# A change to a kernel

A Trainium2 kernel in raw Bass. Each change is traced through the code before it is run; then its result is given, and at the end why.

## The inputs

The reference program's inputs, by name, type and shape:

~~~text
x: float32 [2, 1024, 256]
ctx_1024: float32 [2, 154, 256]
mask_BxS2_bf1: bool [2, 154]
mask_Bx1xSxS2_bk1: bool [2, 1, 1024, 154]
g_xattn: float32 [4]
g_ffn: float32 [4]
L0_xattn_Wq: float32 [256, 256]
L0_xattn_Wk: float32 [256, 256]
L0_xattn_Wv: float32 [256, 256]
L0_xattn_Wo: float32 [256, 256]
L0_ffn_router_w: float32 [8, 256]
L0_ffn_w1: float32 [8, 256, 1024]
L0_ffn_w2: float32 [8, 1024, 256]
L1_xattn_Wq: float32 [256, 256]
L1_xattn_bq: float32 [256]
L1_xattn_Wkv: float32 [256, 512]
L1_xattn_bkv: float32 [512]
L1_xattn_Wo: float32 [256, 256]
L1_xattn_bo: float32 [256]
L1_ffn_g1: float32 [256]
L1_ffn_w_qkv: float32 [256, 768]
L1_ffn_w_o: float32 [256, 256]
L1_ffn_g2: float32 [256]
L1_ffn_w_router: float32 [256, 8]
L1_ffn_w1: float32 [8, 256, 512]
L1_ffn_w2: float32 [8, 512, 256]
L2_ffn_router_w: float32 [8, 256]
L2_ffn_w1: float32 [8, 256, 1024]
L2_ffn_w2: float32 [8, 1024, 256]
L3_xattn_Wq: float32 [256, 256]
L3_xattn_bq: float32 [256]
L3_xattn_Wk: float32 [256, 256]
L3_xattn_bk: float32 [256]
L3_xattn_Wv: float32 [256, 256]
L3_xattn_bv: float32 [256]
L3_xattn_Wo: float32 [256, 256]
L3_xattn_bo: float32 [256]
L3_ffn_W1: float32 [4, 256, 1024]
L3_ffn_b1: float32 [4, 1024]
L3_ffn_W2: float32 [4, 1024, 256]
L3_ffn_b2: float32 [4, 256]
L3_ffn_Wg: float32 [256, 4]
L3_ffn_bg: float32 [4]
~~~

## The kernel

This version passes the check below. Parts that the changes do not touch are left out, as marked.

~~~python
from contextlib import ExitStack
import numpy as np
import concourse.bass as bass
from concourse import mybir
ALU = mybir.AluOpType
ACT = mybir.ActivationFunctionType
F32 = mybir.dt.float32
BF16 = mybir.dt.bfloat16
I32 = mybir.dt.int32
U8 = mybir.dt.uint8
AX_X = mybir.AxisListType.X
P = 128
B = 2
S = 1024
# ... lines 15 to 20 left out
NT = T // P
TPB = S // P
# ... lines 23 to 36 left out
        self.n_exp, self.ks, self.n_tiles, self.stride = n_exp, ks, n_tiles, stride
# ... lines 38 to 44 left out
    def next(self):
        self.total += 1
        return self.total + self.earlier
    def turn(self, i, per):
        self.first, self.earlier, self.per = self.total, i * per, per
# ... lines 50 to 94 left out
def build(nc, a, out):
# ... lines 96 to 103 left out
    def at(sem, n):
        return begun[sem] + n
    def advance(*grown):
        for sem, n in grown:
            begun[sem] += n
    dve_step = semaphore("dve_step")
    chosen = semaphore("chosen")
    cleared = semaphore("cleared")
    counted = semaphore("counted")
# ... lines 113 to 117 left out
    exps_made = semaphore("exps_made")
# ... lines 119 to 121 left out
    kept_made = semaphore("kept_made")
    loaded = semaphore("loaded")
    logits = semaphore("logits")
# ... lines 125 to 127 left out
    pe_out = semaphore("pe_out")
# ... lines 129 to 155 left out
    tables_in = semaphore("tables_in")
    member = semaphore("member")
    membership_kept = semaphore("membership_kept")
    placed = semaphore("placed")
    place_out = semaphore("place_out")
# ... lines 161 to 188 left out
    def sbuf(name, shape, dt=F32):
        named[name] = named.get(name, 0) + 1
        return nc.sbuf_tensor(name + (str(named[name]) if named[name] > 1 else ""), shape, dt)
    with ctx:
        ps = ctx.enter_context(nc.psum_tensor("banks", [P, 8, 512], F32))
# ... lines 194 to 210 left out
        def prepare():
            with ExitStack() as own:
                def tmp(name, shape, dt=F32):
                    return own.enter_context(sbuf(name, shape, dt))
# ... lines 215 to 262 left out
            advance((loaded, 16 * 8), (x_loaded, 16), (pe_out, 3), (cst, 1), (cleared, 1), (filled, 16 * -(-SLOT_TILES // NT)))
        def normalise(src, dst, mean, eps, gcol=None, also=None):
            with nc.Block() as block:
                @block.vector
                def _(dve):
# ... lines 268 to 276 left out
                    if mean:
                        nc.vector.tensor_scalar(nrm[:, 0, :], mv[:, :, 1], eps, None, ALU.add).then_inc(dve_step, 1)
                        dve.wait_ge(dve_step, at(dve_step, step.next()))
                    else:
                        nc.vector.tensor_tensor(nrm[:, 1, :], mv[:, :, 0], mv[:, :, 0], ALU.mult).then_inc(dve_step, 1)
                        dve.wait_ge(dve_step, at(dve_step, step.next()))
                        nc.vector.scalar_tensor_tensor(nrm[:, 0, :], mv[:, :, 1], eps, nrm[:, 1, :], ALU.add, ALU.add).then_inc(dve_step, 1)
# ... lines 284 to 295 left out
                    advance((dve_step, step.total))
# ... lines 297 to 321 left out
            advance((var_ready, 1), (std_ready, 1), (row_ready, NT), (pe_out, NT // 2), (evac, NT // 2))
        def load_weights(pairs, meanwhile=None):
# ... lines 324 to 334 left out
            advance((loaded, 16 * len(pairs)))
        def transpose_weights(pairs):
# ... lines 337 to 348 left out
                def _(act):
                    for n, (dst, src) in enumerate(pairs):
                        for ki in range(KD):
                            act.wait_ge(pe_out, at(pe_out, 2 * n + ki + 1))
                            nc.scalar.copy(dst[:, ki, :], ps[:, (n % 4) * 2 + ki, 0:D]).then_inc(evac, 1)
# ... lines 354 to 360 stand in the diff
                    flat = CT[:, :, :, :].rearrange("p k b l -> p k (b l)")
                    for ch in range(ch_n):
                        if ch >= 2:
                            pe.wait_ge(evac, at(evac, ch - 1))
                        for bank, w, bias in ((ch % 2, wkA, bkA), (2 + ch % 2, wkB, bkB)):
# ... lines 366 to 388 left out
                def _(dve):
                    step = Steps()
                    for ch in range(ch_n):
                        dve.wait_ge(pe_out, at(pe_out, ch + 1))
                        src = ps[:, ch % 2, 0:B * L].rearrange("p (b l) -> p b l", b=B)
                        if cosk is not None:
# ... lines 395 to 400 left out
                            nc.vector.tensor_tensor(kr[:, 0], kr[:, 0], kr[:, 1], ALU.add).then_inc(dve_step, 1)
# ... lines 402 to 415 left out
                    advance((dve_step, step.total))
            advance((pe_out, ch_n), (evac, ch_n), (v_out, 2 * B))
        def attention0():
            with ExitStack() as own:
                def tmp(name, shape, dt=F32):
                    return own.enter_context(sbuf(name, shape, dt))
# ... lines 422 to 425 left out
                with ExitStack() as own2:
                    R = [own2.enter_context(sbuf(f"a0r{i}", [P, KD, D], F32)) for i in range(4)]
# ... lines 428 to 431 left out
                keys_values(KB, VM, VT, 8, hm8, float(D) ** -0.5, wk, wv)
# ... lines 433 to 449 left out
                advance((pe_out, 8))
# ... lines 451 to 459 left out
                for b in range(B):
                    with nc.Block() as block:
# ... lines 462 to 484 left out
                        def _(dve):
# ... lines 486 to 502 left out
                            advance((dve_step, step.total))
# ... lines 504 to 513 left out
                        def _(act):
                            for u, rows, m, hh in units:
                                act.wait_ge(max_ready, at(max_ready, u + 1))
                                nc.scalar.activation(EX[0:rows, u, :].rearrange("p (n q) -> p n q", n=2), ps[0:rows, 2 * (u % 2):2 * (u % 2) + 2, :],
                                                         ACT.Exp, bias=nm[0:rows, u:u + 1], accum_out=sm[0:rows, u:u + 1]).then_inc(probs, 1)
                    advance((scores_made, H + NG), (max_ready, H + NG), (probs, H + NG), (v_scaled, 1), (pv, 8), (sums_copied, 8),
                            *((s_, 256) for s_ in heads_stored))
                project_out(wo, None, tg[:, 0:1])
        def route(mode, n_exp, wr, gate, plan, bias=None, capacity=None):
            R = n_exp * NT
            ks, n_tiles = plan.ks, plan.n_tiles
            with ExitStack() as own:
                def tmp(name, shape, dt=F32):
                    return own.enter_context(sbuf("r_" + name, shape, dt))
                pr = tmp("pr", [P, n_exp, NT])
                w = tmp("w", [P, n_exp, NT])
                oh = [tmp(f"oh{i}", [P, n_exp, NT]) for i in range(2)]
                m = tmp("m", [P, 8, NT])
                ohT = [tmp(f"ohT{i}", [P, P]) for i in range(2)]
# ... lines 533 to 539 stand in the diff
                firstof, earlier, sameexp, before, through, first_tile, tile_rows, spare = plan.tables
                begun_tiles = tmp("begun_tiles", [P, SLOT_TILES])
                place = tmp("place", [P, 2, NT])
                def bc(v):
                    return v.unsqueeze(1).broadcast_to([P, n_exp, NT])
                def by_tile(v):
                    return v.rearrange("p e c -> p c e")
                with nc.Block() as block:
                    @block.tensor
                    def _(pe):
# ... lines 550 to 557 left out
                        if mode == "first":
                            pe.wait_ge(tables_in, at(tables_in, 128))
                            for i in range(2):
                                pe.wait_ge(chosen, at(chosen, i + 1))
                                nc.tensor.transpose(ps[:, 1 + i, 0:P], oh[i][:, :, :].rearrange("p e c -> p (e c)"), ident[:, :]).then_inc(pe_out, 1)
                            for i in range(2):
                                pe.wait_ge(counted, at(counted, i + 1))
                                nc.tensor.matmul(ps[:, 3 + i, 0:1], earlier[:, :], cs[i][:, P - 1:P], start=True, stop=True).then_inc(pe_out, 1)
                            for i in range(2):
                                pe.wait_ge(kept_made, at(kept_made, i + 1))
                                nc.tensor.transpose(ps[:, 5 + i, 0:P], keep[i][:, :], ident[:, :]).then_inc(pe_out, 1)
                        if mode == "best":
# ... lines 570 to 579 stand in the diff
                        if mode == "top2" or mode == "top1":
                            pe.wait_ge(tables_in, at(tables_in, 128))
                        pe.wait_ge(placed, at(placed, 1))
                        nc.tensor.transpose(ps[0:R, 7, 0:P], taken[:, :, :].rearrange("p e c -> p (e c)"), ident[:, :]).then_inc(place_out, 1)
                        pe.wait_ge(placed, at(placed, 2))
                        nc.tensor.matmul(ps[0:R, 7, P:P + 1], earlier[0:R, 0:R], cs[0][0:R, P - 1:P], start=True, stop=True)
                        nc.tensor.matmul(ps[0:R, 7, P + 1:P + 2], sameexp[0:R, 0:R], cs[0][0:R, P - 1:P], start=True, stop=True).then_inc(place_out, 1)
                        pe.wait_ge(placed, at(placed, 3))
                        nc.tensor.matmul(ps[0:R, 7, P + 2:P + 3], before[0:R, 0:R], col[0:R, 2:3], start=True, stop=True)
                        nc.tensor.matmul(ps[0:R, 7, P + 3:P + 4], through[0:R, 0:R], col[0:R, 2:3], start=True, stop=True).then_inc(place_out, 1)
                        pe.wait_ge(placed, at(placed, 4))
                        nc.tensor.transpose(ps[:, 7, 0:R], cs[1][0:R, :], ident[0:R, 0:R])
                        nc.tensor.matmul(ps[0:1, 7, 256:256 + n_tiles], first_tile[0:R, 0:1], begun_tiles[0:R, 0:n_tiles],
                                         start=True, stop=True).then_inc(place_out, 1)
                    @block.scalar
                    def _(act):
                        act.wait_ge(logits, at(logits, 1))
                        nc.scalar.activation(pr[:, :, :], pr[:, :, :], ACT.Exp).then_inc(exps_made, 1)
                    @block.vector
                    def _(dve):
# ... lines 600 to 605 left out
                        nc.vector.tensor_tensor(pr[:, :, :], pr[:, :, :], bc(m[:, 0, :]), ALU.subtract).then_inc(logits, 1)
                        dve.wait_ge(exps_made, at(exps_made, 1))
                        nc.vector.tensor_reduce(m[:, 0, :], by_tile(pr[:, :, :]), AX_X, ALU.add).then_inc(dve_step, 1)
# ... lines 609 to 613 left out
                        dve.wait_ge(tables_in, at(tables_in, 128))
                        for i in range(ks):
                            nc.vector.tensor_reduce(m[:, 2 + i, :], by_tile(pr[:, :, :]), AX_X, ALU.max).then_inc(dve_step, 1)
                            dve.wait_ge(dve_step, at(dve_step, step.next()))
                            nc.vector.tensor_tensor(w[:, :, :], pr[:, :, :], bc(m[:, 2 + i, :]), ALU.is_equal).then_inc(dve_step, 1)
# ... lines 619 to 623 left out
                            ins = nc.vector.tensor_tensor(oh[i][:, :, :], w[:, :, :], bc(m[:, 4, :]), ALU.is_equal)
                            ins.then_inc(dve_step, 1)
                            dve.wait_ge(dve_step, at(dve_step, step.next()))
                            if i == 0 and ks == 2:
                                nc.vector.scalar_tensor_tensor(pr[:, :, :], oh[0][:, :, :], -2.0, pr[:, :, :], ALU.mult, ALU.add).then_inc(dve_step, 1)
                                dve.wait_ge(dve_step, at(dve_step, step.next()))
                        if mode == "top1":
                            nc.vector.tensor_scalar(G[:, :, :], oh[0][:, :, :], gate, None, ALU.mult).then_inc(dve_step, 1)
                            dve.wait_ge(dve_step, at(dve_step, step.next()))
                        if mode in ("first", "top2"):
                            eps = 1e-9 if mode == "top2" else 0.0
                            nc.vector.scalar_tensor_tensor(m[:, 5, :], m[:, 2, :], eps, m[:, 3, :], ALU.add, ALU.add).then_inc(dve_step, 1)
# ... lines 636 to 642 left out
                        if mode == "first":
                            nc.vector.engine_nop().then_inc(chosen, 2)
                            for i in range(2):
# ... lines 646 to 648 left out
                                nc.vector.tensor_tensor_scan(cs[i][:, :], ones[:, 0:P], ohT[i][:, :], 0.0, ALU.mult, ALU.add).then_inc(counted, 1)
                            for i in range(2):
                                dve.wait_ge(counted, at(counted, i + 1))
                                dve.wait_ge(pe_out, at(pe_out, 4 + i))
                                nc.vector.tensor_scalar(cs[i][:, :], cs[i][:, :], ps[:, 3 + i, 0:1], float(capacity), ALU.add, ALU.is_le).then_inc(dve_step, 1)
                                dve.wait_ge(dve_step, at(dve_step, step.next()))
                                nc.vector.tensor_tensor(keep[i][:, :], cs[i][:, :], ohT[i][:, :], ALU.mult).then_inc(kept_made, 1)
# ... lines 656 to 658 left out
                        if mode in ("first", "top2", "best"):
                            dst = w if mode == "best" else G
# ... lines 661 to 663 left out
                            nc.vector.tensor_tensor(dst[:, :, :], part[:, :, :], taken[:, :, :], ALU.add).then_inc(dve_step, 1)
                            dve.wait_ge(dve_step, at(dve_step, step.next()))
                        if mode == "best":
                            nc.vector.engine_nop().then_inc(chosen, 1)
                            gT = ohT[0]
                            dve.wait_ge(pe_out, at(pe_out, 2))
# ... lines 670 to 695 stand in the diff
                            dve.wait_ge(dve_step, at(dve_step, step.next()))
# ... lines 697 to 703 stand in the diff
                        dve.wait_ge(place_out, at(place_out, 1))
                        nc.vector.tensor_copy(ohT[0][0:R, :], ps[0:R, 7, 0:P]).then_inc(dve_step, 1)
                        dve.wait_ge(dve_step, at(dve_step, step.next()))
                        nc.vector.tensor_tensor_scan(cs[0][0:R, :], ones[0:R, 0:P], ohT[0][0:R, :], 0.0, ALU.mult, ALU.add).then_inc(placed, 1)
                        dve.wait_ge(place_out, at(place_out, 2))
                        nc.vector.tensor_copy(col[0:R, 3:5], ps[0:R, 7, P:P + 2]).then_inc(dve_step, 1)
                        dve.wait_ge(dve_step, at(dve_step, step.next()))
                        nc.vector.tensor_scalar(ohT[1][0:R, 0:NT], tile_rows[0:R, 0:NT], col[0:R, 4:5], None, ALU.is_lt, ALU.add,
                                                accum_out=col[0:R, 2:3]).then_inc(placed, 1)
                        dve.wait_ge(place_out, at(place_out, 3))
                        nc.vector.tensor_copy(col[0:R, 5:7], ps[0:R, 7, P + 2:P + 4]).then_inc(dve_step, 1)
                        dve.wait_ge(dve_step, at(dve_step, step.next()))
                        nc.vector.tensor_scalar(cs[1][0:R, :], cs[0][0:R, :], col[0:R, 3:4], col[0:R, 5:6], ALU.add, ALU.add)
                        nc.vector.tensor_scalar(begun_tiles[0:R, 0:n_tiles], tile_rows[0:R, 0:n_tiles], col[0:R, 6:7], None, ALU.is_ge).then_inc(placed, 1)
                        dve.wait_ge(place_out, at(place_out, 4))
                        nc.vector.tensor_scalar(plan.offset[0:1, :], ps[0:1, 7, 256:256 + n_tiles], float(n_exp - 1), float(plan.stride), ALU.min, ALU.mult)
                        nc.vector.tensor_tensor(taken[:, :, :], taken[:, :, :], ps[:, 7, 0:R].rearrange("p (e c) -> p e c", e=n_exp), ALU.mult).then_inc(dve_step, 1)
                        dve.wait_ge(dve_step, at(dve_step, step.next()))
                        for i in range(ks):
                            nc.vector.tensor_tensor(part[:, :, :], taken[:, :, :], oh[i][:, :, :], ALU.mult)
                            nc.vector.tensor_tensor(w[:, :, :], G[:, :, :], oh[i][:, :, :], ALU.mult).then_inc(dve_step, 1)
                            dve.wait_ge(dve_step, at(dve_step, step.next()))
# ... lines 726 to 741 stand in the diff
                ("first_tile", [P, 1]), ("tile_rows", [P, SLOT_TILES]), ("spare", [P, 2, NT]))]
            w1 = tmp("w1", [P, n_exp, KD, ff])
            w2 = tmp("w2", [P, n_exp, ff // P, D])
            bs = None if b1d is None else tmp("bs", [1, n_exp, KD * ff])
            with nc.Block() as block:
                @block.sync
                def _(sp):
                    for table, source in zip(tables, (a["firstof"].rearrange("p (e c) -> p e c", e=E8), a["earlier"], a["sameexp"],
                                                      a["experts_before"], a["experts_through"], a["first_tile"], a["tile_rows"],
                                                      a["spare"].rearrange("p (i c) -> p i c", i=2))):
                        sp.dma_start(table[...], source).then_inc(tables_in, 16)
# ... lines 753 to 761 left out
        def experts(ff, weights, func, plan, rows, gcol=None):
            n_exp, ks, n_tiles, stride = plan.n_exp, plan.ks, plan.n_tiles, plan.stride
            fc = ff // P
            put, result = a["expert_rows"], a["expert_results"][0:n_tiles * P, :]
            with ExitStack() as own:
                def tmp(name, shape, dt=F32):
                    return own.enter_context(sbuf("e_" + name, shape, dt))
# ... lines 769 to 778 left out
                with nc.Block() as block:
                    @block.gpsimd
                    def _(pool):
                        for c in range(NT):
                            for i in range(ks):
                                nc.gpsimd.indirect_dma_start(put, bass.IndirectOffsetOnAxis(ap=plan.to[:, i, c:c + 1], axis=0),
                                                             rows[:, c, :], None).then_inc(rows_put, 16)
                        pool.wait_ge(rows_put, at(rows_put, 16 * ks * NT))
                n_loaded = 16 * (2 * n_exp + (2 if bs is not None else 0))
                advance((rows_put, 16 * ks * NT))
# ... lines 789 to 932 left out
                with nc.Block() as block:
# ... lines 934 to 940 left out
                    def _(dve):
                        step = Steps()
                        for g in range(NT // 4):
                            dve.wait_ge(rows_in[g], at(rows_in[g], 64 * ks))
# ... lines 945 to 953 left out
                def tmp(name, shape, dt=F32):
                    return own.enter_context(sbuf(name, shape, dt))
# ... lines 956 to 1004 left out
                def tmp(nm_, shape, dt=F32):
                    return own.enter_context(sbuf(name + nm_, shape, dt))
# ... lines 1007 to 1023 left out
        def attention1():
            with ExitStack() as own:
                def tmp(name, shape, dt=F32):
                    return own.enter_context(sbuf("a1" + name, shape, dt))
# ... lines 1028 to 1047 left out
                with nc.Block() as block:
                    @block.vector
                    def _(dve):
# ... lines 1051 to 1056 left out
                        nc.vector.tensor_scalar(mf[:, :], mf[:, :], -1.0, 3e38, ALU.add, ALU.mult).then_inc(cst, 1)
# ... lines 1058 to 1064 left out
                def tmp(name, shape, dt=F32):
                    return own.enter_context(sbuf("a3" + name, shape, dt))
# ... lines 1067 to 1079 left out
        def bf16_parts(items):
            with ExitStack() as own:
                def tmp(name, shape, dt=F32):
                    return own.enter_context(sbuf("p_" + name, shape, dt))
                F = tmp("F", [P, 2, 512])
                turned2 = tmp("turned", [P, 2, 512])
                R = tmp("R", [P, 3, 512])
                PB = tmp("PB", [P, 4, 3, 512], BF16)
                n_items = len(items)
                with nc.Block() as block:
# ... lines 1090 to 1106 left out
                    def _(dve):
                        step = Steps()
                        def project(i):
# ... lines 1110 to 1122 left out
                            nc.vector.tensor_tensor(F[:, i % 2, 0:n], turned2[:, 0, 0:n], turned2[:, 1, 0:n], ALU.add).then_inc(f_ready, 1)
# ... lines 1124 to 1139 left out
                        advance((dve_step, step.total))
# ... lines 1141 to 1154 left out
                    def _(sp):
                        for i, (_, n, ch, col, _, _, _, _, parts, _) in enumerate(items):
                            sp.wait_ge(parts_ready, at(parts_ready, i + 1))
                            sp.dma_start(parts.rearrange("(i r) t -> r i t", i=3)[ch * P:(ch + 1) * P, :, col:col + n],
# ... lines 1159 to 1161 left out
                advance((pe_out, n_items), (f_ready, n_items), (first_cast, n_items), (rest_ready, n_items), (second_cast, n_items),
                        (parts_ready, n_items), *((parts_stored[j], 16 * len(range(j, n_items, 4))) for j in range(4)))
        def attention_by_heads(name, nk, causal, values, mask=None, mask_row=None):
            kts = [(t * P, min(P, nk - t * P)) for t in range(-(-nk // P))]
            if causal is not None:
                by_query = [[(j, half * 512, min(512, (j + 1) * P - half * 512), 0)] for j in range(TPB) for half in range(1 + j // 4)]
                by_key = [(t, q0, min(S - q0, 512)) for t in range(TPB) for q0 in range(t * P, S, 512)]
                at_block = {t: sum(TPB - u for u in range(t)) for t in range(TPB)}
                n_blocks = at_block[TPB - 1] + 1
            else:
                per = 512 // nk
                by_query = [[(j, 0, nk, (j - j0) * nk) for j in range(j0, min(j0 + per, TPB))] for j0 in range(0, TPB, per)]
                by_key = [(t, q0, 512) for t in range(len(kts)) for q0 in range(0, S, 512)]
                at_block = {t: TPB * t for t in range(len(kts))}
                n_blocks = TPB * len(kts)
            n1, n2 = len(by_query), len(by_key)
            groups = [[(t, max(QW * g, t * P) if causal is not None else QW * g) for t in range(len(kts))
                       if causal is None or t * P < QW * (g + 1)] for g in range(4)]
            rounds = [[(g, t, q0, QW * (g + 1) - q0, n == len(groups[g]) - 1) for g in range(4) if n < len(groups[g])
                       for t, q0 in [groups[g][n]]] for n in range(max(map(len, groups)))]
# ... lines 1182 to 1185 left out
            with ExitStack() as own:
                def tmp(nm_, shape, dt=F32):
                    return own.enter_context(sbuf(name + nm_, shape, dt))
                QS = [tmp(f"QS{i}", [P, T], BF16) for i in range(2)]
                KS = [tmp(f"KS{i}", [P, B * nk], BF16) for i in range(2)]
                PT = [tmp(f"PT{i}", [P, n_blocks, P]) for i in range(2)]
# ... lines 1192 to 1228 left out
                advance((cleared, 2), (cst, 4), (loaded, 64 if mask_row is not None else 0))
                with nc.Block() as block:
# ... lines 1231 to 1248 left out
                    def _(pe):
                        def step(h, par, turn, b, find, make, add, store):
                            u = 2 * h + b
                            def maxima(i):
# ... lines 1253 to 1264 left out
                                for j, k0, n, col in by_query[i]:
                                    diagonal = causal is not None and k0 + n == (j + 1) * P
                                    ins = nc.tensor.matmul(bank[:, col:col + n], q[:, b * S + j * P:b * S + (j + 1) * P],
                                                           k[:, b * nk + k0:b * nk + k0 + n], start=(mask is None),
                                                           stop=not diagonal and (mask is None or j == by_query[i][-1][0]), skip_group_check=(mask is not None))
                                    if diagonal:
                                        ins = nc.tensor.matmul(bank[:, n - P:n], identb[:, :], causal, start=False, stop=True)
                                ins.then_inc(by_query_out, 1)
                            ub, upar = (b + 1) % 2, (par + 1) % 2 if b == 0 else par
                            def turn_maxima():
                                pe.wait_ge(split_ready, at(split_ready, u))
                                for j in range(TPB):
                                    ins = nc.tensor.matmul(ps[0:3, MAXIMA + j // 4, (j % 4) * P:(j % 4 + 1) * P], N3[:, ub, j, :], identb[:, :],
                                                           start=True, stop=True)
                                ins.then_inc(max_turned, 1)
                            def probabilities(i):
# ... lines 1281 to 1285 left out
                                t, q0, n = by_key[i]
                                k0, kn = kts[t]
                                bank = ps[0:kn, BY_KEY + (ub * n2 + i) % 2, :]
                                diagonal = causal is not None and q0 == t * P
                                ins = nc.tensor.matmul(bank[:, 0:n], k[:, ub * nk + k0:ub * nk + k0 + kn], q[:, ub * S + q0:ub * S + q0 + n],
                                                       start=True, stop=not diagonal and mask is None)
                                if diagonal:
                                    ins = nc.tensor.matmul(bank[:, 0:P], causal, identb[:, :], start=False, stop=True)
                                if mask is not None:
                                    for j in range(n // P):
                                        ins = nc.tensor.matmul(bank[:, j * P:(j + 1) * P], mask[:, ub * TPB + q0 // P + j, k0:k0 + kn], identb[:, :],
                                                               start=False, stop=(j == n // P - 1))
                                ins.then_inc(by_key_out, 1)
                            def sums(i):
                                if i == 0:
                                    pe.wait_ge(exp_made, at(exp_made, (u - 1) * n2))
                                    pe.wait_ge(values_in, at(values_in, u - 1))
                                    if not isinstance(u, int) or u > 3:
# ... lines 1304 to 1312 stand in the diff
                            ops = [("f", i, (i + .5) / n1) for i in range(n1) if find]
                            ops += [("m", i, .5 + .5 * (i + .5) / n2 if causal is None else .3 + .7 * (i + .5) / n2) for i in range(n2) if make]
                            ops += [("t", 0, .45 if causal is None else .25)] if make else []
                            ops += [("a", i, (i + .6) / len(rounds)) for i in range(len(rounds)) if add]
                            for kind, i, _ in sorted(ops, key=lambda o: o[2]):
# ... lines 1318 to 1327 left out
                    def _(dve):
                        def step(h, par, turn, b, find, make, add, store):
                            u = 2 * h + b
                            if make:
                                if not isinstance(u, int) or u > 2:
                                    dve.wait_ge(sums_out, at(sums_out, u - 2))
                                ub = (b + 1) % 2
                                for dst, src in values(h - 1 if b == 0 else h, ub, Vh[ub]):
                                    ins = nc.vector.tensor_copy(dst, src)
                                ins.then_inc(values_in, 1)
                            if find:
# ... lines 1339 to 1346 left out
                                m = (5 if causal is not None else 4) * u
                                if causal is not None:
# ... lines 1349 to 1362 left out
                    def _(act):
                        def step(h, par, turn, b, find, make, add, store):
                            u = 2 * h + b
                            ub, upar = (b + 1) % 2, (par + 1) % 2 if b == 0 else par
                            if store:
                                act.wait_ge(sums_out, at(sums_out, u - 2))
                                if not isinstance(u, int) or u > 4:
                                    act.wait_ge(result_stored[ub], at(result_stored[ub], 16 * (h - 2 if b == 0 else h - 1)))
                                nc.scalar.copy(SB[ub][:, :], ps[0:SR, SUMS + ub, 0:QW]).then_inc(sums_copied, 1)
                            if not make:
                                return
                            act.wait_ge(max_turned, at(max_turned, u))
                            nc.scalar.copy(QS[upar][0:3, ub * S:(ub + 1) * S],
                                           ps[0:3, MAXIMA:MAXIMA + 2, :].rearrange("p n q -> p (n q)")).then_inc(max_stacked, 1)
# ... lines 1377 to 1386 stand in the diff
                    def _(pool):
                        def step(h, par, turn, b, find, make, add, store):
                            u = 2 * h + b
                            if store and b == 0:
                                pool.wait_ge(by_key_out, at(by_key_out, (u - 2) * n2))
                                nc.gpsimd.tensor_tensor(QS[par][0:3, :], zeros, zeros, ALU.add).then_inc(stack_zero[par], 1)
                            if store:
                                ub = (b + 1) % 2
                                pool.wait_ge(sums_copied, at(sums_copied, u - 2))
                                v = h - 2 if b == 0 else h - 1
                                nc.gpsimd.dma_start(a["attended"][bass.ds((2 * v + ub) * P, SR), :], SB[ub][:, :]).then_inc(result_stored[ub], 16)
# ... lines 1398 to 1404 left out
                advance((by_query_out, U * n1), (max_found, U * n1), (max_step, (5 if causal is not None else 4) * U), (split_ready, U), (max_turned, U), (max_stacked, U),
                        (by_key_out, U * n2), (exp_made, U * n2), (sums_out, U), (sums_copied, U), (values_in, U),
                        *((s, 16 * len(pairs) * 2 * H // 2) for s in stack_in), *((s, H // 2 + 1) for s in stack_zero), *((s, 16 * H) for s in result_stored))
        def project_out(wo, bo, gate, Z=None):
            with ExitStack() as own:
                def tmp(name, shape, dt=F32):
                    return own.enter_context(sbuf("o_" + name, shape, dt))
# ... lines 1412 to 1419 left out
                with nc.Block() as block:
# ... lines 1421 to 1452 left out
                    def _(dve):
# ... lines 1454 to 1468 left out
                        for c in range(NT):
                            dve.wait_ge(y_out, at(y_out, c + 1))
                            y = ps[:, c % 4, 0:D]
                            if Z is not None:
                                nc.vector.tensor_tensor(Z[:, c, :], y, Z[:, c, :], ALU.add).then_inc(x_used, 1)
                            else:
                                nc.vector.scalar_tensor_tensor(X[:, c, :], y, gate, X[:, c, :], ALU.mult, ALU.add).then_inc(x_used, 1)
            advance((sums_loaded, 16), (recip_made, 6), (recip_stored, 16), (loaded, 32), (pe_out, 8), (divided, 8), (y_out, NT), (x_used, NT),
                    (att_in[0], 128), (att_in[1], 128))
        def block1():
            with ExitStack() as own:
                def tmp(name, shape, dt=F32):
                    return own.enter_context(sbuf(name, shape, dt))
# ... lines 1482 to 1484 left out
                with ExitStack() as own2:
# ... lines 1486 to 1503 left out
                    advance((pe_out, 1))
# ... lines 1505 to 1511 left out
                route("best", E8, wr, tg[:, 5:6], plan, capacity=CAPACITY1)
                with nc.Block() as block:
                    @block.vector
                    def _(dve):
                        for c in range(NT):
                            nc.vector.scalar_tensor_tensor(X[:, c, :], Z[:, c, :], tg[:, 5:6], X[:, c, :], ALU.mult, ALU.add)
                experts(512, weights, ACT.Relu, plan, rows, gc[:, 1, :])
        def self_attention(Z):
            with ExitStack() as own:
                def tmp(name, shape, dt=F32):
                    return own.enter_context(sbuf("s_" + name, shape, dt))
                wo = tmp("wo", [P, KD, D])
                causal = tmp("causal", [P, P])
                causalb = tmp("causalb", [P, P], BF16)
                V = tmp("V", [P, NT, D])
                with ExitStack() as own2:
# ... lines 1528 to 1533 left out
                    load_weights([(w[:, :, :], a["L1_ffn_w_qkv"].rearrange("(k p) d -> p k d", p=P)),
                                  (wo[:, :, :], a["L1_ffn_w_o"].rearrange("(k p) d -> p k d", p=P)),
                                  (cos[:, :], a["cos2"]), (sin[:, :], a["sin2"]), (causal[:, :], a["causal"])])
                    with nc.Block() as block:
                        @block.vector
                        def _(dve):
                            swap_pairs(nc.vector, wx[:, :, :], w[:, :, 0:2 * D])
                            nc.vector.tensor_copy(causalb[:, :], causal[:, :])
# ... lines 1542 to 1565 left out
                def tmp(name, shape, dt=F32):
                    return own.enter_context(sbuf(name, shape, dt))
# ... lines 1568 to 1577 left out
                def tmp(name, shape, dt=F32):
                    return own.enter_context(sbuf(name, shape, dt))
# ... lines 1580 to 1590 left out
        def alignment():
# ... lines 1592 to 1599 left out
            with ExitStack() as own:
                def tmp(name, shape, dt=F32):
                    return own.enter_context(sbuf("t_" + name, shape, dt))
# ... lines 1603 to 1605 left out
                R = tmp("R", [LN, 4, W + 1])
# ... lines 1607 to 1610 left out
                with ExitStack() as own2:
# ... lines 1612 to 1616 left out
                    with nc.Block() as block:
# ... lines 1618 to 1643 left out
                        def _(dve):
# ... lines 1645 to 1648 left out
                            for m, (b, r, n) in enumerate(outs):
# ... lines 1650 to 1653 left out
                                nc.vector.tensor_scalar(DD[0:rows, m % 4, :], ps[0:rows, m, :], aa[0:rows, r * B + b:r * B + b + 1], 0.0,
                                                            ALU.add, ALU.max).then_inc(dist2, 1)
# ... lines 1656 to 1673 left out
                with nc.Block() as block:
                    @block.vector
                    def _(dve):
                        dve.sem_inc(row_free, 3)
                        step = Steps()
                        with dve.Fori(0, NF // 8) as t:
                            step.turn(t, 8)
                            for q8 in range(8):
# ... lines 1682 to 1686 left out
                                nc.vector.tensor_tensor_scan(R[:, q, 1:W + 1], M[:, q, :],
                                                                 CD[:, bass.ds(t * 8 + q8, 1), :].rearrange("p s w -> p (s w)"),
                                                                 R[:, q, 0:1], ALU.min, ALU.add).then_inc(row_made, 1)
# ... lines 1690 to 1693 left out
                        nc.vector.tensor_scalar(CC[:, :, :], CC[:, :, :], 0.0, 2.0, ALU.is_gt, ALU.mult).then_inc(dve_step, 1)
                        dve.wait_ge(dve_step, at(dve_step, step.next()))
                        nc.vector.scalar_tensor_tensor(CC[:, :, :], CC[:, :, :], -1.0, NL[:, :, 1:W + 1], ALU.add, ALU.mult).then_inc(dve_step, 1)
# ... lines 1697 to 1723 left out
                    def _(pool):
# ... lines 1725 to 1732 left out
                        def keep(m, s, slot):
# ... lines 1734 to 1744 left out
                with nc.Block() as block:
# ... lines 1746 to 1766 left out
                    def _(dve):
# ... lines 1768 to 1771 left out
                        for c in range(NT):
                            dve.wait_ge(pe_out, at(pe_out, c + 1))
                            nc.vector.scalar_tensor_tensor(X[:, c, :], ps[:, c % 8, 0:D], tg[:, 2:3], X[:, c, :], ALU.mult, ALU.add).then_inc(x_used, 1)
# ... lines 1775 to 1815 left out
~~~

## The check

Each version is built for the chip and then run in the instruction-level simulator with its race detector on. The run must end, and the outputs must be finite and agree with the reference within bounds. A version can fail by a data race, a semaphore race, a deadlock, NaN or inf, wrong values, a read of memory that it has not written, or a refusal by the build. The simulator fills memory that was never written with NaN and refuses most reads of bytes that still belong to an earlier tile. The race detector takes semaphore waits and drains, with what follows from them, as order. Queue order serves between TensorE's matmuls and transposes, except in the row-tile case below; on another engine it does not order a compute instruction's write after an earlier compute instruction's read, whatever the distance. It also counts as data races, when nothing orders them, two engines on one PSUM bank and 32-partition quadrant, reads included; two matmuls from different row tiles of one tiling mode into one bank and quadrant; and two Pool instructions in which different Q7 cores both read or both write the same 16 partitions, the cores being counted from each operand's start partition. A wait on an engine's compute instruction covers its earlier compute instructions. Most reads of SBUF or PSUM bytes last written under another tensor's name are refused, padding included.

## Change 1, to the kernel above

~~~diff
--- before.py
+++ after.py
@@ -354,7 +354,6 @@
             advance((pe_out, 2 * len(pairs)), (evac, 2 * len(pairs)))
         def keys_values(KB, VM, VT, heads, mask, scale, wkA, wv, wkB=None, bkA=None, bkB=None, bv=None, cosk=None, sink=None, kr=None):
             ch_n = H // heads
-            n_ps = B * 2
             with nc.Block() as block:
                 @block.tensor
                 def _(pe):
@@ -533,7 +532,8 @@
                 cs = [tmp(f"cs{i}", [P, P]) for i in range(2)]
                 keep = [tmp(f"keep{i}", [P, P]) for i in range(2)]
                 col = tmp("col", [P, 8])
-                thr = tmp("thr", [P, 4], I32)
+                thr = tmp("thr", [P, 5], I32)
+                reached = tmp("reached", [P, 4])
                 G = tmp("G", [P, n_exp, NT])
                 taken = tmp("taken", [P, n_exp, NT])
                 part = tmp("part", [P, n_exp, NT])
@@ -570,10 +570,10 @@
                             pe.wait_ge(tables_in, at(tables_in, 128))
                             pe.wait_ge(chosen, at(chosen, 1))
                             nc.tensor.transpose(ps[:, 1, 0:P], w[:, :, :].rearrange("p e c -> p (e c)"), ident[:, :]).then_inc(pe_out, 1)
-                            for i in range(31):
+                            for i in range(16):
                                 pe.wait_ge(counted, at(counted, i + 1))
-                                nc.tensor.matmul(ps[:, 2 + i % 2, 0:1], sameexp[:, :], col[:, 0:1], start=True, stop=True).then_inc(pe_out, 1)
-                            pe.wait_ge(counted, at(counted, 32))
+                                nc.tensor.matmul(ps[:, 2 + i % 2, 0:3], sameexp[:, :], col[:, 5:8], start=True, stop=True).then_inc(pe_out, 1)
+                            pe.wait_ge(counted, at(counted, 17))
                             nc.tensor.matmul(ps[:, 4, 0:1], earlier[:, :], cs[0][:, P - 1:P], start=True, stop=True).then_inc(pe_out, 1)
                             pe.wait_ge(kept_made, at(kept_made, 1))
                             nc.tensor.transpose(ps[:, 5, 0:P], keep[0][:, :], ident[:, :]).then_inc(pe_out, 1)
@@ -670,26 +670,33 @@
                             nc.vector.memset(thr[:, 0:1], 0)
                             nc.vector.tensor_copy(gT[:, :], ps[:, 1, 0:P]).then_inc(dve_step, 1)
                             dve.wait_ge(dve_step, at(dve_step, step.next()))
-                            for i in range(30):
-                                bit = 1 << (29 - i)
-                                nc.vector.tensor_scalar(thr[:, 1:2], thr[:, 0:1], bit, None, ALU.bitwise_or).then_inc(dve_step, 1)
+                            for i in range(15):
+                                low = 1 << (28 - 2 * i)
+                                for n in range(3):
+                                    ins = nc.vector.tensor_scalar(thr[:, 2 + n:3 + n], thr[:, 0:1], (n + 1) * low, None, ALU.bitwise_or)
+                                ins.then_inc(dve_step, 1)
                                 dve.wait_ge(dve_step, at(dve_step, step.next()))
-                                nc.vector.tensor_scalar(cs[1][:, :], gT[:, :], thr[:, 1:2].bitcast(F32), None, ALU.is_ge, ALU.add,
-                                                            accum_out=col[:, 0:1]).then_inc(counted, 1)
+                                for n in range(3):
+                                    ins = nc.vector.tensor_scalar((cs[0], cs[1], keep[0])[n][:, :], gT[:, :], thr[:, 2 + n:3 + n].bitcast(F32), None, ALU.is_ge, ALU.add,
+                                                                  accum_out=col[:, 5 + n:6 + n])
+                                ins.then_inc(counted, 1)
                                 dve.wait_ge(pe_out, at(pe_out, 3 + i))
-                                nc.vector.tensor_scalar(thr[:, 2:3], ps[:, 2 + i % 2, 0:1], float(capacity), float(bit), ALU.is_ge, ALU.mult).then_inc(dve_step, 1)
+                                nc.vector.tensor_scalar(reached[:, 0:3], ps[:, 2 + i % 2, 0:3], float(capacity), None, ALU.is_ge, ALU.add,
+                                                        accum_out=reached[:, 3:4]).then_inc(dve_step, 1)
                                 dve.wait_ge(dve_step, at(dve_step, step.next()))
-                                nc.vector.tensor_tensor(thr[:, 0:1], thr[:, 0:1], thr[:, 2:3], ALU.bitwise_or).then_inc(dve_step, 1)
+                                nc.vector.tensor_scalar(thr[:, 1:2], reached[:, 3:4], float(low), None, ALU.mult).then_inc(dve_step, 1)
+                                dve.wait_ge(dve_step, at(dve_step, step.next()))
+                                nc.vector.tensor_tensor(thr[:, 0:1], thr[:, 0:1], thr[:, 1:2], ALU.bitwise_or).then_inc(dve_step, 1)
                                 dve.wait_ge(dve_step, at(dve_step, step.next()))
                             t32 = thr[:, 0:1].bitcast(F32)
-                            nc.vector.tensor_scalar(keep[1][:, :], gT[:, :], t32, None, ALU.is_gt, ALU.add, accum_out=col[:, 0:1]).then_inc(counted, 1)
+                            nc.vector.tensor_scalar(keep[1][:, :], gT[:, :], t32, None, ALU.is_gt, ALU.add, accum_out=col[:, 5:6]).then_inc(counted, 1)
                             nc.vector.tensor_scalar(ohT[1][:, :], gT[:, :], t32, None, ALU.is_equal).then_inc(dve_step, 1)
                             dve.wait_ge(dve_step, at(dve_step, step.next()))
                             nc.vector.tensor_tensor_scan(cs[0][:, :], ones[:, 0:P], ohT[1][:, :], 0.0, ALU.mult, ALU.add).then_inc(counted, 1)
-                            dve.wait_ge(pe_out, at(pe_out, 33))
-                            nc.vector.tensor_scalar(col[:, 1:2], ps[:, 2, 0:1], -1.0, float(capacity), ALU.mult, ALU.add).then_inc(dve_step, 1)
-                            dve.wait_ge(dve_step, at(dve_step, step.next()))
-                            dve.wait_ge(pe_out, at(pe_out, 34))
+                            dve.wait_ge(pe_out, at(pe_out, 18))
+                            nc.vector.tensor_scalar(col[:, 1:2], ps[:, 3, 0:1], -1.0, float(capacity), ALU.mult, ALU.add).then_inc(dve_step, 1)
+                            dve.wait_ge(dve_step, at(dve_step, step.next()))
+                            dve.wait_ge(pe_out, at(pe_out, 19))
                             nc.vector.tensor_scalar(cs[1][:, :], cs[0][:, :], ps[:, 4, 0:1], col[:, 1:2], ALU.add, ALU.is_le).then_inc(dve_step, 1)
                             dve.wait_ge(dve_step, at(dve_step, step.next()))
                             nc.vector.tensor_tensor(cs[1][:, :], cs[1][:, :], ohT[1][:, :], ALU.mult).then_inc(dve_step, 1)
@@ -697,7 +704,7 @@
                             nc.vector.tensor_tensor(cs[1][:, :], cs[1][:, :], keep[1][:, :], ALU.add).then_inc(dve_step, 1)
                             dve.wait_ge(dve_step, at(dve_step, step.next()))
                             nc.vector.tensor_tensor(keep[0][:, :], cs[1][:, :], gT[:, :], ALU.mult).then_inc(kept_made, 1)
-                            dve.wait_ge(pe_out, at(pe_out, 35))
+                            dve.wait_ge(pe_out, at(pe_out, 20))
                             nc.vector.tensor_scalar(G[:, :, :], ps[:, 5, 0:P].rearrange("p (e c) -> p e c", e=n_exp), gate, None, ALU.mult).then_inc(dve_step, 1)
                             dve.wait_ge(dve_step, at(dve_step, step.next()))
                         nc.vector.tensor_scalar(taken[:, :, :], G[:, :, :], 0.0, None, ALU.not_equal).then_inc(placed, 1)
@@ -726,16 +733,16 @@
                             nc.vector.tensor_reduce(place[:, i, :], by_tile(part[:, :, :]), AX_X, ALU.add)
                             nc.vector.tensor_reduce(plan.weight[:, i, :], by_tile(w[:, :, :]), AX_X, ALU.add).then_inc(dve_step, 1)
                             dve.wait_ge(dve_step, at(dve_step, step.next()))
-                        at_ = place[:, 0:ks, :]
-                        nc.vector.scalar_tensor_tensor(spare[:, 0:ks, :], at_, 0.0, spare[:, 0:ks, :], ALU.is_equal, ALU.mult).then_inc(dve_step, 1)
+                        place_of = place[:, 0:ks, :]
+                        nc.vector.scalar_tensor_tensor(spare[:, 0:ks, :], place_of, 0.0, spare[:, 0:ks, :], ALU.is_equal, ALU.mult).then_inc(dve_step, 1)
                         dve.wait_ge(dve_step, at(dve_step, step.next()))
-                        nc.vector.scalar_tensor_tensor(spare[:, 0:ks, :], at_, -1.0, spare[:, 0:ks, :], ALU.add, ALU.add).then_inc(dve_step, 1)
+                        nc.vector.scalar_tensor_tensor(spare[:, 0:ks, :], place_of, -1.0, spare[:, 0:ks, :], ALU.add, ALU.add).then_inc(dve_step, 1)
                         dve.wait_ge(dve_step, at(dve_step, step.next()))
                         nc.vector.tensor_copy(plan.to[:, 0:ks, :], spare[:, 0:ks, :])
                         nc.vector.tensor_scalar(plan.back[:, 0:ks, :], spare[:, 0:ks, :], float(n_tiles * P - 1), None, ALU.min).then_inc(dve_step, 1)
                         dve.wait_ge(dve_step, at(dve_step, step.next()))
                         advance((dve_step, step.total))
-            advance((tables_in, 128), (logits, 1), (exps_made, 1), (pe_out, {"first": 7, "best": 35}.get(mode, 1)), (chosen, {"first": 2, "best": 1}.get(mode, 0)), (counted, {"first": 2, "best": 32}.get(mode, 0)), (kept_made, {"first": 2, "best": 1}.get(mode, 0)), (placed, 4), (place_out, 4))
+            advance((tables_in, 128), (logits, 1), (exps_made, 1), (pe_out, {"first": 7, "best": 20}.get(mode, 1)), (chosen, {"first": 2, "best": 1}.get(mode, 0)), (counted, {"first": 2, "best": 17}.get(mode, 0)), (kept_made, {"first": 2, "best": 1}.get(mode, 0)), (placed, 4), (place_out, 4))
         def load_experts(tmp, n_exp, ff, w1d, w2d, b1d=None, b2d=None):
             tables = [tmp("t_" + name, shape) for name, shape in (
                 ("firstof", [P, E8, NT]), ("earlier", [P, P]), ("sameexp", [P, P]), ("before", [P, P]), ("through", [P, P]),
@@ -1304,9 +1311,9 @@
                                         pe.wait_ge(sums_copied, at(sums_copied, u - 3))
                                 for g, t, q0, n, last in rounds[i]:
                                     kn = kts[t][1]
-                                    block_ = at_block[t] + (q0 // P - t if causal is not None else q0 // P)
+                                    first_block = at_block[t] + (q0 // P - t if causal is not None else q0 // P)
                                     ins = nc.tensor.matmul(ps[32 * g:32 * g + VW, SUMS + b, q0 % QW:q0 % QW + n], Vh[b][0:kn, t, :],
-                                                           PT[b][0:kn, block_:block_ + n // P, :].rearrange("p c q -> p (c q)"),
+                                                           PT[b][0:kn, first_block:first_block + n // P, :].rearrange("p c q -> p (c q)"),
                                                            start=(i == 0), stop=last)
                                 if i == len(rounds) - 1:
                                     ins.then_inc(sums_out, 1)
@@ -1377,10 +1384,10 @@
                             for i, (t, q0, n) in enumerate(by_key):
                                 act.wait_ge(by_key_out, at(by_key_out, (u - 1) * n2 + i + 1))
                                 kn = kts[t][1]
-                                block_ = at_block[t] + (q0 // P - t if causal is not None else q0 // P)
+                                first_block = at_block[t] + (q0 // P - t if causal is not None else q0 // P)
                                 if i == 0 and (not isinstance(u, int) or u > 2):
                                     act.wait_ge(sums_out, at(sums_out, u - 2))
-                                nc.scalar.activation(PT[ub][0:kn, block_:block_ + n // P, :].rearrange("p c q -> p (c q)"),
+                                nc.scalar.activation(PT[ub][0:kn, first_block:first_block + n // P, :].rearrange("p c q -> p (c q)"),
                                                      ps[0:kn, BY_KEY + (ub * n2 + i) % 2, 0:n], ACT.Exp).then_inc(exp_made, 1)
                         by_heads(act.Fori, step)
                     @block.gpsimd
~~~

### Trace

1. The hunks in order:
   - `keys_values` loses `n_ps = B * 2`.
   - `route` tiles: `thr` grows from 4 to 5 I32 columns; `reached` [P, 4] F32 is new.
   - PE, mode "best": 31 one-column matmuls become 16 matmuls of `col[:, 5:8]` into `ps[:, 2 + i % 2, 0:3]`; the next wait on `counted` goes from 32 to 17.
   - DVE, mode "best": 30 one-bit trips become 15 two-bit trips using `thr`, `cs[0]`, `cs[1]`, `keep[0]`, `col[:, 5:8]` and `reached`. The final count moves to `col[:, 5:6]`, the bank read to 3, and the `pe_out` waits to 18, 19 and 20.
   - `at_` becomes `place_of`; the route's `advance` gets 20 and 17.
   - `block_` becomes `first_block` on PE and ACT.

2. `n_ps`: does anything still use it? The printed parts of `keys_values` do not. Lines 366 to 388 and some others of that function are left out, so the printed lines cannot settle it; no fault shows.

3. The renames. `at_` is used in three printed places, all changed, and `at(...)` is a different name. `block_` is defined and used within one loop on PE and one on ACT; both definitions and every printed use change, with the same formula. These alter no instruction.

4. The `counted` sequence. DVE increments once per trip, because only the last of the three count instructions carries `ins.then_inc(counted, 1)`: values 1 to 15. The `keep[1]` instruction makes 16 and the scan 17. PE waits for 1 to 16 in `range(16)`, then for 17. The route advances by 17, so the base for later calls agrees.

5. The `pe_out` sequence. The old code waits for 2 before copying `gT` and for `3 + i` in the loop, so one increment precedes the transpose, from lines left out. The transpose is 2. Matmuls i = 0 to 14 give 3 to 17, matching `at(pe_out, 3 + i)`. Matmul i = 15 gives 18, the `earlier` matmul 19, the transpose of `keep[0]` 20. The DVE waits are 18, 19, 20 and the advance is 20. The old 33, 34, 35 follow the same count with 31 matmuls.

6. Could the two engines wait on each other? At trip 0 DVE posts counted 1 before waiting for pe_out 3, and PE posts 3 after counted 1. At trip 14 it is 15 against 17. After the loop, 16 and 17 are both posted before DVE waits for 18, and `kept_made` is posted before the wait for 20. No cycle arises.

7. Candidates: `thr[:, 2 + n:3 + n]` for n = 0 to 2 covers columns 2, 3, 4 of five. Only the third increments `dve_step`, followed by a wait. Are the first two ordered before the counts that read them as pointer scalars? The Trainium skill's VectorE page warns that the pipeline drain does not make a same-engine read after write safe, so a semaphore is needed. The check states that a wait on an engine's compute instruction covers its earlier compute instructions, so the wait on the third covers all. At trip 0 the `memset` of column 0 carries no increment, but the following `tensor_copy` does, and its wait covers both.

8. Write after read on these columns. Trip 1 rewrites columns 2 to 4, which trip 0's counts read. Between them come the pe_out 3 wait (behind counted 1) and three `dve_step` waits. Column 0 is rewritten by the OR only after all candidate writes were waited for. Column 1 is written by the multiply and read by the OR, with a wait between and another after.

9. Counts: three `tensor_scalar` with `accum_out` to `col[:, 5]`, 6 and 7, within [P, 8]. Their main outputs go to three different tiles, so they do not collide with one another. Next trip's rewrites come after waits. PE reads `col[:, 5:8]` after `counted`, and DVE rewrites it only after `pe_out`. All 128 partitions and all three columns are written before the first PE read.

10. Does the scratch use of `cs[0]` and `keep[0]` destroy something live? In "best" mode, the printed first meaningful write of `cs[0]` is the scan after the loop, and of `keep[0]` the product with `gT`. Both come after waits covering the scratch writes, and PE reads them only after counted 17 and kept_made 1. `gT` is `ohT[0]`, untouched by the trips.

11. PSUM. Trip i uses bank 2 + i % 2. PE writes bank 2 at i = 2 after counted 3, which follows the `dve_step` wait on DVE's read of bank 2 at i = 0. Matmul 15 writes bank 2 + 1 = 3, and DVE now reads `ps[:, 3, 0:1]`. While DVE reads bank 3, PE may write bank 4 for the `earlier` matmul: different banks, so no collision under the skill's PSUM bank × quadrant rule. Matmul 15 also multiplies columns 6 and 7 from trip 14: finite and ordered, and results 1 and 2 are unread.

12. Step counting. Each trip has four increments of `dve_step` (candidates, reached, multiply, OR) and four `step.next()`. The closing `advance((dve_step, step.total))` is taken from the same counter, so 15 trips add 60.

13. Values. `low` is 1 << 28 at i = 0, 1 << 14 at i = 7, 1 at i = 14; the pairs cover bits 29 down to 0, the same thirty bits as before. Counts do not rise as the threshold rises, so the number of candidates with count ≥ capacity equals the two-bit digit. `reached[:, 3:4]` sums three 0/1 values, and times `float(low)` gives at most 3·2^28, exact in fp32 and below 2^31 for the I32 output. The low bits of column 0 are zero, so the OR inserts the digit. The result is the greatest threshold still reaching capacity, as in the old search. The largest candidate pattern is 0x3FFFFFFF, a finite float below 2, so no NaN pattern is formed.

14. Could the accumulators mix? The three counts each have their own `accum_out`; the old single count repeated 30 times only worked if each started afresh. `reached` is the same form with one PSUM input and an immediate scalar, legal on VectorE; its main output takes columns 0 to 2 and the accumulator column 3, disjoint.

15. Operand legality. The bitwise OR has an I32 input and output with integer immediates such as 3 << 28, representable exactly either as raw bits or as a float. The matmul has 128 rows and three fp32 columns inside one bank. The new tiles start at partition 0, and all operands are fp32 or I32. `reached` and the fifth column add about 20 bytes per partition, a small growth.

16. Later uses of `col`: columns 3:5, 2:3 and 5:7 are written in the placement code before being read, after pe_out 20 has passed, so no PE read of columns 5 to 7 is pending. `col[:, 1:2]` still has its wait; `col[:, 0:1]` has no printed reader left.

17. Weighing: no printed place yields a fault. The riskiest new access is the count's read of candidate columns 2 and 3, whose writers carry no increment; it is closed by `ins.then_inc(dve_step, 1)` on the third and the wait after it. The bank change to 3 agrees with matmul 15. What remains open is an unseen use of `n_ps`. The version is expected to pass.

Verdict before the run: it passes the check (chance of passing: 94 in 100).

### Result

The version passed the check.

## Why change 1 passed

A near version failed with a data race:

~~~text
RaceCondition: Single-core race (core 0)
WRITE(r_cs12) without proper synchronization with prior op WRITE(r_cs12) which is DVE instruction #1888, but this WRITE is only synchronized with DVE instructions through #1887.
Prior Instruction I-8703 : DVE TensorScalarPtr wait:S[dve_step]>=119 out=[dt.float32@r_cs12_set:[[128, 128], [1, 128]], dt.float32@r_col2_set+5:[[8, 128], [1, 1]]] in=[dt.float32@r_ohT02_set:[[128, 128], [1, 128]], dt.float32@r_thr2_set+2:[[5, 128], [1, 1]]] op0=AluOpType.is_ge reverse0=False op1=AluOpType.add reverse1=False apply_transpose=False is_tensor_scalar_addr=False is_scalar_tensor_tensor=False is_tensor_tensor_scan=False negate_second_output=False 
[cut]
~~~

From that version to this one:

~~~diff
--- before.py
+++ after.py
@@ -678,5 +678,5 @@
                                 dve.wait_ge(dve_step, at(dve_step, step.next()))
                                 for n in range(3):
-                                    ins = nc.vector.tensor_scalar(cs[1][:, :], gT[:, :], thr[:, 2 + n:3 + n].bitcast(F32), None, ALU.is_ge, ALU.add,
+                                    ins = nc.vector.tensor_scalar((cs[0], cs[1], keep[0])[n][:, :], gT[:, :], thr[:, 2 + n:3 + n].bitcast(F32), None, ALU.is_ge, ALU.add,
                                                                   accum_out=col[:, 5 + n:6 + n])
                                 ins.then_inc(counted, 1)
~~~

The easiest place to break is the run of three counts in each two-bit trip. Each is a `tensor_scalar` that must write a full [128, 128] comparison result even though only its `accum_out` column is wanted, and only the last carries `ins.then_inc(counted, 1)`. No wait stands between them, so their outputs must not overlap. The line that keeps this right is `(cs[0], cs[1], keep[0])[n][:, :]`, with `col[:, 5 + n:6 + n]` for the sums.

In the near version every count wrote `cs[1][:, :]`. Its message reports a write of `r_cs12` unsynchronized with an earlier write, whose operands `r_col2_set+5` and `r_thr2_set+2` make it the count n = 0. The later write is not named; it is likely n = 1, the next count. The message has it synchronized only through #1887, the instruction before the n = 0 count's #1888. The rule comes from the message: VectorE queue order does not order two writes of the same bytes. The skill pages warn of same-engine reads after writes.

The old kernel made one count per trip into `cs[1]`, followed by `dve.wait_ge(pe_out, at(pe_out, 3 + i))` and `dve_step` waits before the next. Those waits still separate trips here, and the scratch tiles are refilled later, before any use. Whether the near version would misbehave on a chip is not run.

The trace in hindsight. The forecast was right. Step 9 decided it: the three main outputs "go to three different tiles", the sums go to columns 5, 6 and 7, and later trips rewrite them only after waits. Step 10 added that `cs[0]` and `keep[0]` hold nothing live then. Step 17 ranked the candidate columns as the riskiest access, while the near version broke at the outputs of step 9. The recounts hold: `pe_out` ends at 20, `counted` at 17, and 15 trips of four make 60. Step 2 rested on left-out lines for `n_ps`; the pass shows that removing it broke nothing in the build or the checked run.

To carry over. When one VectorE instruction with an accumulator output becomes several with no wait between them, check that their unwanted main outputs, as well as their accumulator columns, land in disjoint bytes.
